# A change to a kernel

A Trainium2 kernel in raw Bass. Each change is traced through the code before it is run; then its result is given, and at the end why.

## The inputs

From the reference program:

~~~python
kernel_name = 'mk_perceiver_d1_seqx_r2_0ea943'
~~~

The reference program's inputs, by name, type and shape:

~~~text
x: float32 [2, 512, 512]
ctx_2048: float32 [2, 8192, 1024]
mask_BxS2_if0: int32 [2, 8192]
L0_xattn_W_in: float32 [512, 512]
L0_xattn_b_in: float32 [512]
L0_xattn_g_res: float32 [512]
L0_xattn_g_init: float32 [1024]
L0_attn_w_qkv: float32 [512, 1536]
L0_attn_b_qkv: float32 [1536]
L0_attn_w_out: float32 [512, 512]
L0_attn_b_out: float32 [512]
L0_ffn_Wg: float32 [512, 8]
L0_ffn_W1: float32 [8, 512, 1024]
L0_ffn_b1: float32 [8, 1024]
L0_ffn_W2: float32 [8, 1024, 512]
L0_ffn_b2: float32 [8, 512]
~~~

## The kernel

This version passes the check below. Parts that the changes do not touch are left out, as marked.

~~~python
import math
from contextlib import ExitStack
import concourse.bass as bass
from concourse import mybir
F32 = mybir.dt.float32
F32R = mybir.dt.float32r
BF16 = mybir.dt.bfloat16
I32 = mybir.dt.int32
U32 = mybir.dt.uint32
ALU = mybir.AluOpType
ACT = mybir.ActivationFunctionType
AX = mybir.AxisListType
P = 128
B, L, D = 2, 512, 512
T = B * L
NT = T // P
LT = L // P
DC = D // P
# ... lines 19 to 21 left out
HEADS, HD = D // 32, 32
# ... lines 23 to 27 left out
ORDER = [b * (L // P) + i for b in range(B) for i in range(AROWS // P)] + \
        [b * (L // P) + i for b in range(B) for i in range(AROWS // P, L // P)]
E, H = 8, 1024
HC = H // P
# ... lines 32 to 35 left out
SLOT_TILES = 2 * T // P + E - 1
FULL_TILES = 2 * T // P
LATE = SLOT_TILES - FULL_TILES
TC = SLOT_TILES + 1
WQ = 4
WCOLS = DC * H + HC * D
QCOLS = WCOLS // WQ
def perceiver_layer(nc, x_in, ctx_in, lens_in, w_in, b_in, g_res, g_init, w_qkv, b_qkv, w_out, b_out,
                    w_gate, w1, b1, w2, b2, out):
    x_rows = x_in.rearrange("b (i p) d -> p (b i) d", p=P)
    with ExitStack() as ctx:
        def sem(name):
            return ctx.enter_context(nc.semaphore(name))
# ... lines 49 to 51 left out
        banks = [t[:] for t in banks_lo] + [head_banks[:, h, :] for h in range(4)] + [t[:] for t in banks_hi]
        BASE = 16512
        K = 1024
        def place(name, shape, dtype, at):
            return nc.alloc_sbuf_tensor_at(name, shape, dtype, offset=BASE + at)
        x_res = place("x_res", [P, NT, D], F32, 0)
        SMALL, RAW, MID, BIG = 16 * K, 27 * K, 43 * K, 79 * K
# ... lines 59 to 68 left out
        ident = small("ident", [P, P], F32)
        before = small("before", [P, P], F32)
# ... lines 71 to 90 left out
        patches = place("patches", [P, B * LT, D], F32, BIG + 32 * K)
        decay = place("decay", [P, B * LT, L], F32, BIG + 48 * K)
        w_in_sb = place("w_in_sb", [P, DC, D], F32, BIG + 64 * K)
        w_inT_hi = place("w_inT_hi", [P, DC, D], F32R, BIG + 72 * K)
        w_inT_lo = [place(f"w_inT_lo{k}", [P, D], F32R, at) for k, at in
# ... lines 96 to 98 left out
        hn = place("hn", [P, 2, D], F32, BIG + 84 * K)
# ... lines 100 to 108 left out
        plug = place("plug", [P, B, L], F32, BIG + 103 * K)
        ones_f = place("ones_f", [P, L], F32, BIG + 107 * K)
        gap = place("gap", [P, 2, L], F32, BIG + 109 * K)
        blocks = place("blocks", [16, B, 16, 32], BF16, BIG + 113 * K)
        b_in_row = place("b_in_row", [P, D], F32, BIG + 126 * K)
        g_init_row = place("g_init_row", [P, D], F32, BIG + 117 * K)
# ... lines 115 to 118 left out
        wq_raw = [place(f"wq_raw{k}", [P, 3 * D], F32, at) for k, at in
                  enumerate((RAW, RAW + 6 * K, MID + 24 * K, MID + 30 * K))]
        b_v_row = small("b_v_row", [P, D], F32)
        b_out_row = small("b_out_row", [P, D], F32)
# ... lines 123 to 126 left out
        wq_hi = place("wq_hi", [P, DC, 3 * D], F32R, BIG)
        wq_lo = place("wq_lo", [P, DC, 3 * D], F32R, BIG + 88 * K)
        xn = place("xn", [P, 2, D], F32, BIG + 24 * K)
# ... lines 130 to 142 left out
        w_out_sb = place("w_out_sb", [P, DC, D], F32, MID + 16 * K)
        w_out_hi = [place(f"w_out_hi{k}", [P, D], F32R, BIG + at * K) for k, at in enumerate((32, 34, 124, 126))]
        w_out_lo = place("w_out_lo", [P, DC, D], F32R, MID + 16 * K)
        v_sb = place("v_sb", [P, B * AT, D], F32, MID + 24 * K)
        w_gate_sb = small("w_gate_sb", [P, DC, E], F32)
        x3 = place("x3", [P, 2, D], F32, MID + 24 * K)
# ... lines 149 to 205 left out
        tile_used = small("tile_used", [1, TC], I32)
        late_count = small("late_count", [1, LATE], I32)
        slot_token = small("slot_token", [P, TC], I32)
        slot_add = small("slot_add", [P, TC], I32)
        late_scrap = small("late_scrap", [1, LATE, 8], F32)
# ... lines 211 to 215 left out
        x_gath = place("x_gath", [P, 2, D], F32, MID + 32 * K)
        xT_hi = place("xT_hi", [P, DC, P], F32R, MID)
        xT_lo = place("xT_lo", [P, DC, P], F32R, MID + 2 * K)
        h_sb = place("h_sb", [P, H], F32, MID + 4 * K)
        hT_hi = place("hT_hi", [P, HC, P], F32R, MID + 8 * K)
        hT_lo = place("hT_lo", [P, HC, P], F32R, MID + 12 * K)
        b1_row = place("b1_row", [P, 2, H], F32, MID + 16 * K)
        b2_row = place("b2_row", [P, 2, D], F32, MID + 24 * K)
        y_sb = place("y_sb", [P, 2, D], F32, MID + 28 * K)
        y_late = place("y_late", [P, LATE, D], F32, 0)
        w_hi = place("w_hi", [P, 2 * WCOLS], F32R, BIG)
        w_lo = place("w_lo", [P, 2 * WCOLS], F32R, BIG + 64 * K)
        x3_dram = nc.dram_tensor("x3_rows", (T + P, D), F32, kind="Internal").ap()
        sum_dram = nc.dram_tensor("sum_rows", (T + (LATE + 1) * P, D), F32, kind="Internal").ap()
# ... lines 230 to 259 left out
        out_stored = [sem("out_stored0"), sem("out_stored1")]
# ... lines 261 to 266 left out
        scores_asked, scores_cast, scored = sem("scores_asked"), sem("scores_cast"), sem("scored")
        raw_loaded, hi_split, lo_split = sem("raw_loaded"), sem("hi_split"), sem("lo_split")
        raw_loaded = [raw_loaded, sem("raw_loaded1")]
        b1_loaded = [sem("b1_loaded0"), sem("b1_loaded1")]
        b2_loaded = [sem("b2_loaded0"), sem("b2_loaded1")]
        picked, gathered = sem("picked"), [sem("gathered0"), sem("gathered1")]
        xg_turned, xT_hi_ready, xT_lo_ready, up_done, h_ready, h_turned2, hT_hi_ready, hT_lo_ready, down_done = (
            sem(n) for n in ("xg_turned", "xT_hi_ready", "xT_lo_ready", "up_done", "h_ready", "h_turned2",
                             "hT_hi_ready", "hT_lo_ready", "down_done"))
        y_added, y_scaled = sem("y_added"), sem("y_scaled")
        y_stored = [sem("y_stored0"), sem("y_stored1")]
        x2_stored = sem("x2_stored")
# ... lines 279 to 285 stand in the diff
            def __init__(self, eng, done):
                self.eng, self.done, self.count = eng, done, 0
            def step(self, ins):
                ins.then_inc(self.done, 1)
                self.count += 1
            def join(self):
                self.eng.wait_ge(self.done, self.count)
            def then(self, ins):
                self.step(ins)
                self.join()
        def unit_bank(b, u):
            return (0, 1, 6)[((2 * DC + AT) * b + u) % 3]
        def group_of(n):
            return n // (NWIN * DC), n // NWIN % DC, n % NWIN
# ... lines 300 to 309 stand in the diff
            for k in range(LATE):
                count = eng.value_load(late_count[0:1, bass.ds(k, 1)], min_val=16, max_val=32)
                eng.nop(nofuse=True)
                eng.wait_ge(late_stored[k], count)
                eng.nop(nofuse=True)
        @block.sync
        def _(sp):
            def w_quarter(e, q):
                if q < 2:
                    return w1[bass.ds(e, 1), q * 2 * P:(q + 1) * 2 * P, :].rearrange("a (k p) n -> p (a k) n", p=P)
                return w2[bass.ds(e, 1), (q - 2) * 4 * P:(q - 1) * 4 * P, :].rearrange("a (k p) n -> p (a k) n", p=P)
            def load_quarter(e, q):
                n = H if q < 2 else D
# ... lines 323 to 329 left out
            for b in range(B):
                sp.dma_start(ctx_sb[:, b * LT:(b + 1) * LT, :],
                             ctx_in[b, 0:L, :].rearrange("(k p) d -> p k d", p=P)).then_inc(ctx_loaded[b], 16)
# ... lines 333 to 338 left out
            for i in range(NT):
                sp.wait_ge(x2_ready, i + 1)
                sp.dma_start(sum_dram[i * P:(i + 1) * P, :], x_res[:, i, :]).then_inc(x2_stored, 16)
                sp.wait_ge(x3_ready, i + 1)
                sp.dma_start(x3_dram[i * P:(i + 1) * P, :], x3[:, i % 2, :]).then_inc(x3_stored[i % 2], 16)
                if i == 0:
                    for k in range(LATE + 1):
                        sp.dma_start(sum_dram[T + k * P:T + (k + 1) * P, :], x_res[:, 0, :]).then_inc(x2_stored, 16)
                    sp.dma_start(x3_dram[T:T + P, :], x_res[:, 0, :]).then_inc(x2_stored, 16)
                if i in (1, 2, 6, 7):
                    n = (1, 2, 6, 7).index(i)
                    sp.wait_ge(hi_split, n + 1)
                    sp.wait_ge(lo_split, n + 1)
                    load_quarter((n + 2) // WQ, (n + 2) % WQ)
            def load_b1(t, r, first=False):
# ... lines 354 to 365 stand in the diff
                load = sp.value_load(tile_loads[0:1, bass.ds(t, 1)], min_val=0, max_val=1)
                e = sp.value_load(tile_next[0:1, bass.ds(t, 1)], min_val=0, max_val=E - 1)
                e_after = sp.value_load(tile_after[0:1, bass.ds(t, 1)], min_val=0, max_val=E - 1)
                sp.wait_ge(hi_split, WQ * t + WQ)
                sp.wait_ge(lo_split, WQ * t + WQ)
                sp.nop(nofuse=True)
                with sp.If(load == 1):
                    for q in range(WQ):
                        sp.wait_ge(hi_split, WQ * t + WQ + q + 1)
                        sp.wait_ge(lo_split, WQ * t + WQ + q + 1)
                        load_quarter(e if q < 2 else e_after, q % 2 + 2 if q < 2 else q - 2)
                with sp.Else():
                    for q in range(2):
                        sp.sem_inc(raw_loaded[q], 32)
                sp.nop(nofuse=True)
            sp.wait_ge(tables_ready, 1)
            for r in range(2):
                sp.wait_ge(x3_stored[r], 16 * NT // 2)
            load_b1(0, 0, True)
            load_b2(0, 0, True)
            def tile(t, r, first=False):
                load_b1(t + 1, 1 - r, first)
# ... lines 388 to 402 stand in the diff
            sp.wait_ge(out_stored[1], 16)
        @block.gpsimd
        def _(pool):
            pool.memset(ident[:], 0.0).then_inc(consts, 1)
            pool.memset(before[:], 1.0).then_inc(consts, 1)
            pool.memset(ones_bf[:], 1.0).then_inc(consts, 1)
            pool.memset(lnb[:], LOGP).then_inc(consts, 1)
            pool.memset(ones_f[:], 1.0).then_inc(consts, 1)
            pool.memset(diag16[:], 0.0).then_inc(consts, 1)
            pool.wait_ge(consts, 6)
            pool.affine_select(out=ident[:], in_=ident[:], compare_op=ALU.not_equal, fill=1.0, base=0,
# ... lines 414 to 448 left out
            pool.iota(late_place[:], [[1, TC]], base=-(FULL_TILES - 1), channel_multiplier=0, **exact).then_inc(route_consts, 1)
            for k in range(LATE):
# ... lines 451 to 453 left out
            def gather(t, r, first=False):
                if not first:
                    pool.wait_ge(xg_turned, t - 1)
                pool.tensor_copy(gather_at[r][:], slot_token[:, bass.ds(t, 1)]).then_inc(picked, 1)
                pool.wait_ge(picked, t + 1)
                pool.nop(nofuse=True)
                pool.indirect_dma_start(out=x_gath[:, r, :], out_offset=None, in_=x3_dram,
                                        in_offset=bass.IndirectOffsetOnAxis(ap=gather_at[r][:].bitcast(U32), axis=0)
                                        ).then_inc(gathered[r], 16)
            def pick_score(t, r, first=False):
                if not first:
                    pool.wait_ge(y_scaled, t - 1)
                pool.tensor_copy(score_col[:, r:r + 1], slot_score[:, bass.ds(t, 1)]).then_inc(score_picked, 1)
            def add_rows(t, r, first=False):
                pool.wait_ge(y_scaled, t + 1)
                pool.tensor_copy(add_at[r][:], slot_add[:, bass.ds(t, 1)]).then_inc(placed, 1)
                pool.wait_ge(placed, t + 1)
                if not first:
                    pool.wait_ge(y_stored[1 - r], 16 * (t // 2 + r))
                pool.nop(nofuse=True)
                pool.indirect_dma_start(out=sum_dram, out_offset=bass.IndirectOffsetOnAxis(ap=add_at[r][:].bitcast(U32), axis=0),
                                        in_=y_sb[:, r, :], in_offset=None, compute_op=ALU.add).then_inc(y_stored[r], 16)
            pool.wait_ge(routed, 1)
            pool.wait_ge(x2_stored, 16 * (NT + LATE + 2))
            for r in range(2):
                pool.wait_ge(x3_stored[r], 16 * NT // 2)
            gather(0, 0, True)
            gather(1, 1, True)
            pool.wait_ge(scored, 1)
            pick_score(0, 0, True)
            pick_score(1, 1, True)
# ... lines 485 to 490 stand in the diff
                for r in range(2):
                    gather(2 * j + r, r)
                    pick_score(2 * j + r - 1, 1 - r)
                    add_rows(2 * j + r - 3, 1 - r)
            def late_gather(t):
                pool.wait_ge(xg_turned, t - 1)
                pool.indirect_dma_start(out=x_gath[:, t % 2, :], out_offset=None, in_=x3_dram,
                                        in_offset=bass.IndirectOffsetOnAxis(ap=slot_token[:, t:t + 1].bitcast(U32), axis=0)
# ... lines 499 to 504 stand in the diff
                if k > 0:
                    pool.wait_ge(late_stored[k - 1], before_it)
                    pool.nop(nofuse=True)
                else:
                    for r in range(2):
                        pool.wait_ge(y_stored[r], 16 * (FULL_TILES // 2))
                pool.indirect_dma_start(out=sum_dram, out_offset=bass.IndirectOffsetOnAxis(ap=slot_add[:, t:t + 1].bitcast(U32), axis=0),
                                        in_=y_late[:, k, :], in_offset=None, compute_op=ALU.add).then_inc(late_stored[k], 16)
            pool.wait_ge(late_ready, 1)
            for t in range(FULL_TILES, FULL_TILES + 3):
                late_gather(t)
                if t == FULL_TILES:
                    pick_score(t - 1, 1)
                add_rows(t - 3, (t - 3) % 2)
            for t in range(FULL_TILES + 3, SLOT_TILES):
                late_gather(t)
                late_add(t - 3 - FULL_TILES)
            for k in range(LATE - 3, LATE):
                late_add(k)
        @block.scalar
        def _(act):
            act.dma_start(b_in_row[:], b_in.partition_broadcast(P)).then_inc(rows_loaded, 16)
            act.dma_start(g_init_row[:], g_init[0:D].partition_broadcast(P)).then_inc(rows_loaded, 16)
            act.dma_start(g_res_col[:], g_res.rearrange("(k p) -> p k", p=P), allow_slow_non_contiguous=True).then_inc(rows_loaded, 16)
            act.dma_start(b_qk_col[:], b_qkv[0:2 * D].rearrange("(k p) -> p k", p=P),
                          allow_slow_non_contiguous=True).then_inc(cols_loaded, 16)
            act.dma_start(w_gate_sb[:], w_gate.rearrange("(k p) e -> p k e", p=P)).then_inc(gate_loaded, 16)
            act.dma_start(b_v_row[:], b_qkv[2 * D:3 * D].partition_broadcast(P)).then_inc(cols_loaded, 16)
# ... lines 533 to 570 left out
            def scale_ctx(first, end):
                act.wait_ge(ctx_scale, 1)
                for i in ORDER[first:end]:
                    act.activation(patches[:, i, :], ctx_sb[:, i, 0:D], ACT.Copy,
# ... lines 575 to 650 left out
            def split_hi(base, q, n):
                act.wait_ge(raw_loaded[q % 2], 16 * (2 * n + q // 2) + 16)
                act.activation(w_hi[:, bass.ds(base + q * QCOLS, QCOLS)], w_raw[:, q % 2, :], ACT.Copy).then_inc(hi_split, 1)
# ... lines 654 to 666 left out
            def take_x(t, r):
                act.wait_ge(xg_turned, t + 1)
                act.activation(xT_hi[:].rearrange("p k t -> p (k t)"), banks[5], ACT.Copy).then_inc(xT_hi_ready, 1)
            def take_h(t):
                act.wait_ge(h_turned2, t + 1)
                for a in range(2):
                    last = act.activation(hT_hi[:, 4 * a:4 * a + 4, :].rearrange("p k t -> p (k t)"), banks[2 + a],
                                          ACT.Relu)
                last.then_inc(hT_hi_ready, 1)
            def give_late(t):
                k = t - FULL_TILES
                act.wait_ge(y_added, t + 1)
                act.wait_ge(scored, 1)
                act.activation(y_late[:, k, :], y_late[:, k, :], ACT.Copy, scale=slot_score[:, t:t + 1]).then_inc(y_scaled, 1)
            def give_y(t, r):
                if isinstance(t, int) and t >= FULL_TILES:
                    return give_late(t)
# ... lines 684 to 693 stand in the diff
                    split_next(1)
                    if not last:
                        take_x(t + 1, 1 - r)
                    if not first:
                        give_y(t - 1, 1 - r)
# ... lines 699 to 711 stand in the diff
                    split_hi(base, q, t + 1)
                act.wait_ge(hi_split, WQ * t + WQ)
                act.nop(nofuse=True)
                with act.If(load == 1):
                    base = act.snap((e % 2) * WCOLS)
# ... lines 717 to 729 stand in the diff
            with act.Fori(0, FULL_TILES // 2 - 1) as j:
# ... lines 731 to 741 stand in the diff
            dve.wait_ge(consts, 6)
            dve.wait_ge(lens_loaded, 16)
            own.then(dve.tensor_copy(lens_f[:], lens_i[:].rearrange("p b j -> p (b j)")))
            for b in range(B):
                dve.tensor_tensor_scan(within[:, b, :], ones_f[:, 0:NJ], lens_f[:, b * NJ:(b + 1) * NJ], 0.0,
                                       ALU.mult, ALU.add).then_inc(lens_scanned, 1)
            for i in range(NT):
                if i % LT == 0:
                    dve.wait_ge(x_loaded[i // LT], 16)
                own.step(dve.bn_stats(bn[:, i, :], x_res[:, i, :]))
            own.join()
# ... lines 753 to 762 left out
            own.then(dve.tensor_scalar(wrap[:], bidx[:], 0.0, float(L), ALU.is_lt, ALU.mult))
# ... lines 764 to 906 left out
            def split_lo(base, q, n):
                dve.wait_ge(raw_loaded[q % 2], 16 * (2 * n + q // 2) + 16)
                dve.wait_ge(hi_split, WQ * n + q + 1)
                dve.tensor_tensor(w_lo[:, bass.ds(base + q * QCOLS, QCOLS)], w_raw[:, q % 2, :],
                                  w_hi[:, bass.ds(base + q * QCOLS, QCOLS)].bitcast(F32), ALU.subtract).then_inc(lo_split, 1)
# ... lines 912 to 954 left out
            down = down8[:].unsqueeze(1).to_broadcast([P, NT, E])
            for c in range(2):
                own.then(dve.tensor_reduce(top[c][:], logit[:], AX.X, ALU.max))
                own.then(dve.tensor_tensor(eq[:], logit[:], over_e(top[c][:]), ALU.is_equal))
                own.then(dve.tensor_tensor(eq[:], eq[:], down, ALU.mult))
                own.then(dve.tensor_reduce(rank_key[:], eq[:], AX.X, ALU.max))
                own.then(dve.tensor_tensor(pick[:, c], down, over_e(rank_key[:]), ALU.is_equal))
# ... lines 962 to 969 left out
            dve.sem_inc(ranks_asked, 1)
# ... lines 971 to 983 left out
            own.step(dve.tensor_scalar(pad_row[:, 0:1], token_row[:], float(T), None, ALU.add))
            own.step(dve.tensor_scalar(pad_row[:, 1:2], token_row[:], -1.0, float(-T), ALU.mult, ALU.add))
# ... lines 986 to 1002 left out
            dve.sem_inc(casts_ready, 1)
# ... lines 1004 to 1011 left out
            own.then(dve.tensor_scalar(tile_used[:], tile_e[0:1, :], float(E), None, ALU.is_lt))
# ... lines 1013 to 1020 left out
            dve.sem_inc(tables_ready, 1)
            own.step(dve.tensor_scalar(late_count[:], tile_used[:, FULL_TILES:SLOT_TILES], 16, 16, ALU.mult, ALU.add))
            own.step(dve.tensor_scalar(late_place[:], late_place[:], 0.0, float(P), ALU.max, ALU.mult))
            own.join()
            dve.sem_inc(late_ready, 1)
            own.then(dve.scalar_tensor_tensor(pad_shift[:], slot_token[:], float(T), late_place[:], ALU.is_ge, ALU.mult))
            dve.tensor_tensor(slot_add[:], pad_shift[:], slot_token[:], ALU.add).then_inc(adds_placed, 1)
            left = score[:].rearrange("p c i -> p (c i)")
            for n in range(3):
                own.then(dve.tensor_copy(score_part[n][:], left))
                if n < 2:
                    own.then(dve.tensor_tensor(score_left[n][:], left, score_part[n][:], ALU.subtract))
                    left = score_left[n][:]
# ... lines 1034 to 1037 left out
            dve.sem_inc(scores_asked, 1)
# ... lines 1039 to 1042 left out
            def take_x(t):
                dve.wait_ge(xT_hi_ready, t + 1)
                dve.tensor_tensor(xT_lo[:].rearrange("p k t -> p (k t)"), banks[5],
                                  xT_hi[:].rearrange("p k t -> p (k t)").bitcast(F32), ALU.subtract).then_inc(xT_lo_ready, 1)
            def take_h(t, r):
                dve.wait_ge(up_done, t + 1)
                dve.wait_ge(b1_loaded[r], 16 * (t // 2) + 16)
                for a in range(2):
                    last = dve.tensor_tensor(h_sb[:, a * 512:(a + 1) * 512], banks[a],
                                             b1_row[:, r, a * 512:(a + 1) * 512], ALU.add)
                last.then_inc(h_ready, 1)
            def take_hT(t):
                dve.wait_ge(hT_hi_ready, t + 1)
                for a in range(2):
                    last = dve.scalar_tensor_tensor(hT_lo[:, 4 * a:4 * a + 4, :].rearrange("p k t -> p (k t)"),
                                                    banks[2 + a], 0.0,
                                                    hT_hi[:, 4 * a:4 * a + 4, :].rearrange("p k t -> p (k t)").bitcast(F32),
                                                    ALU.max, ALU.subtract)
                last.then_inc(hT_lo_ready, 1)
            def take_y(t, r, first=False):
# ... lines 1063 to 1077 stand in the diff
                    split_next(1)
                    take_h(t, r)
                    if not last:
                        take_x(t + 1)
                    if not begin:
                        take_y(t - 1, 1 - r, first)
# ... lines 1084 to 1099 stand in the diff
                    split_lo(base, q, t + 1)
                dve.wait_ge(lo_split, WQ * t + WQ)
                dve.nop(nofuse=True)
                with dve.If(load == 1):
                    base = dve.snap((e % 2) * WCOLS)
# ... lines 1105 to 1117 stand in the diff
            tile(1, 1, first=True)
            tile(2, 0, first=True)
            with dve.Fori(1, FULL_TILES // 2 - 1) as j:
# ... lines 1121 to 1129 stand in the diff
            pe.wait_ge(lens_scanned, 2)
            pe.matmul(banks[0][:, 0:B], before[:], within[:, :, NJ - 1], start=True, stop=True).then_inc(prefix_done, 1)
            pe.wait_ge(w_in_loaded, 16)
            for k in range(DC):
                for j in range(DC):
                    last = pe.transpose(banks[(1, 2, 5, 6)[k]][:, j * P:(j + 1) * P], w_in_sb[:, j, k * P:(k + 1) * P], ident[:])
                last.then_inc(w_in_turned, 1)
            def turn_h(n):
                pe.wait_ge(normed, n + 1)
                if n >= 2:
                    pe.wait_ge(hnT_lo_ready, n - 1)
                for k in range(DC):
                    last = pe.transpose(banks[3 + n % 2][:, k * P:(k + 1) * P], hn[:, n % 2, k * P:(k + 1) * P], ident[:])
# ... lines 1143 to 1162 left out
            def turn_xn(m):
# ... lines 1164 to 1168 left out
                for k in range(DC):
                    last = pe.transpose(banks[3 + m % 2][:, k * P:(k + 1) * P], xn[:, m % 2, k * P:(k + 1) * P], ident[:])
# ... lines 1171 to 1224 left out
            def project_v(b, i):
                m = b * AT + i
                free_unit_bank(b, 2 * DC + i)
                for k in range(DC):
                    for n, (w, xt) in enumerate(part_pairs):
                        last = pe.matmul(banks[unit_bank(b, 2 * DC + i)], xt[:, k, m * P:(m + 1) * P],
                                         w[:, k, 2 * D:3 * D], start=(k == 0 and n == 0), stop=(k == DC - 1 and n == 2))
# ... lines 1232 to 1244 left out
            def turn_max(b):
# ... lines 1246 to 1248 left out
                for q in range(2):
                    last = pe.transpose(banks[7][:, q * P:(q + 1) * P],
                                        max_row[:, b, q].rearrange("p h s x -> p (h s x)"), ident[:])
# ... lines 1252 to 1303 left out
            def turn_x3(i):
# ... lines 1305 to 1307 left out
                for k in range(DC):
                    last = pe.transpose(banks[3 + i % 2][:, k * P:(k + 1) * P], x3[:, i % 2, k * P:(k + 1) * P], ident[:])
# ... lines 1310 to 1338 left out
            pe.matmul(banks[7][:, 0:(NT + 1) * E], ones_bf[:], earlier.rearrange("p i e -> p (i e)"), start=True,
                      stop=False)
            pe.matmul(banks[7][:, 0:NT * E], before_bf[:], chosen.rearrange("p i e -> p (i e)"), start=False,
                      stop=True).then_inc(ranked, 1)
            pe.wait_ge(casts_ready, 1)
            for n in range(2 * NT):
                last = pe.matmul(banks[6][:, 0:3 * TC], lo_hot[:, n, :], cast_token[:, n].rearrange("p a t -> p (a t)"),
                                 start=(n == 0), stop=(n == 2 * NT - 1))
            last.then_inc(cast_done, 1)
            def cast_scores():
                pe.wait_ge(scores_asked, 1)
                for n in range(2 * NT):
# ... lines 1351 to 1447 stand in the diff
            up(0, True)
            turn_x(1, 1)
            turn_hidden(0, True)
            tile(1, 1, first=True)
            tile(2, 0)
            with pe.Fori(1, FULL_TILES // 2 - 1) as j:
# ... lines 1454 to 1462 stand in the diff
        'L0_ffn_W2', 'L0_ffn_b2']
def kernel(**inputs):
    import numpy as _np
    import concourse.bacc as _bacc
    from concourse import mybir as _mybir
    from concourse.bass_utils import run_bass_kernel_spmd as _run
    nc = _bacc.Bacc("TRN2", target_bir_lowering=False, num_devices=1)
    arrays, args = {}, []
    for name in _INS:
        a = _np.ascontiguousarray(inputs[name])
        arrays[f"in_{name}_dram"] = a
        args.append(nc.dram_tensor(f"in_{name}_dram", a.shape, _mybir.dt.from_np(a.dtype), kind="ExternalInput").ap())
    args.append(nc.dram_tensor("out_0_dram", (B, L, D), _mybir.dt.float32, kind="ExternalOutput").ap())
# ... lines 1476 to 1478 left out
~~~

## The check

Each version is built for the chip and then run in the instruction-level simulator with its race detector on. The run must end, and the outputs must be finite and agree with the reference within bounds. A version can fail by a data race, a semaphore race, a deadlock, NaN or inf, wrong values, a read of memory that it has not written, or a refusal by the build. The simulator fills memory that was never written with NaN and refuses most reads of bytes that still belong to an earlier tile.

## Change 1, to the kernel above

~~~diff
--- before.py
+++ after.py
@@ -279,7 +279,7 @@
         gate_loaded, score_picked = sem("gate_loaded"), sem("score_picked")
         down_half = sem("down_half")
         placed = sem("placed")
-        adds_placed, late_ready = sem("adds_placed"), sem("late_ready")
+        adds_placed, late_ready, late_cleared = sem("adds_placed"), sem("late_ready"), sem("late_cleared")
         late_stored = [sem(f"late_stored{k}") for k in range(LATE)]
         block = ctx.enter_context(nc.Block())
         class Steps:
@@ -300,10 +300,10 @@
         def out_slot(n):
             b, g, w = group_of(n)
             return 4 * (NWIN * b + w) + g
-        def pass_on(eng, count, n):
+        def pass_on(eng, count, n, by):
             eng.wait_ge(count, n)
             eng.nop(nofuse=True)
-            eng.sem_inc(count, 1)
+            eng.sem_inc(count, by)
         def wait_for_filled(eng):
             for r in range(2):
                 eng.wait_ge(y_stored[r], 16 * (FULL_TILES // 2))
@@ -354,12 +354,18 @@
                 e = sp.value_load(tile_expert[0:1, bass.ds(t, 1)], min_val=0, max_val=E - 1)
                 if not first:
                     sp.wait_ge(h_ready, t - 1)
+                if isinstance(t, int) and t > FULL_TILES:
+                    sp.nop(nofuse=True)
+                    sp.wait_ge(b1_loaded[r], 16 * (t // 2))
                 sp.dma_start(b1_row[:, r, :], b1[bass.ds(e, 1), :].rearrange("a n -> (a n)").partition_broadcast(P)
                              ).then_inc(b1_loaded[r], 16)
             def load_b2(t, r, first=False):
                 e = sp.value_load(tile_expert[0:1, bass.ds(t, 1)], min_val=0, max_val=E - 1)
                 if not first:
                     sp.wait_ge(y_added, t - 1)
+                if isinstance(t, int) and t > FULL_TILES:
+                    sp.nop(nofuse=True)
+                    sp.wait_ge(b2_loaded[r], 16 * (t // 2))
                 sp.dma_start(b2_row[:, r, :], b2[bass.ds(e, 1), :].rearrange("a n -> (a n)").partition_broadcast(P)
                              ).then_inc(b2_loaded[r], 16)
             def load_next_expert(t):
@@ -388,15 +394,17 @@
                 load_next_expert(t)
                 load_b2(t + 1, 1 - r, first)
             tile(0, 0, first=True)
-            with sp.Fori(0, (SLOT_TILES - 3) // 2) as j:
+            with sp.Fori(0, FULL_TILES // 2 - 1) as j:
                 for r in (1, 0):
                     tile(2 * j + 2 - r, r)
-            tile(SLOT_TILES - 2, 1)
+            for t in range(FULL_TILES - 1, SLOT_TILES - 1):
+                tile(t, t % 2)
             load_next_expert(SLOT_TILES - 1)
             for q in range(2):
                 sp.wait_ge(raw_loaded[q], 32 * SLOT_TILES + 48)
-            wait_for_filled(sp)
-            sp.dma_start(out[0], sum_dram[0:L, :]).then_inc(out_stored[0], 16)
+            for r in range(2):
+                sp.wait_ge(b1_loaded[r], 16 * ((SLOT_TILES + 1 - r) // 2))
+                sp.wait_ge(b2_loaded[r], 16 * ((SLOT_TILES + 1 - r) // 2))
             for k in range(LATE):
                 sp.wait_ge(late_stored[k], 32)
             sp.wait_ge(out_stored[0], 16)
@@ -485,6 +493,8 @@
             gather(2, 0)
             gather(3, 1)
             pick_score(2, 0)
+            for k in range(LATE):
+                pool.memset(y_late[:, k, :], 0.0).then_inc(late_cleared, 1)
             pool.wait_ge(adds_placed, 1)
             add_rows(0, 0, True)
             with pool.Fori(2, FULL_TILES // 2) as j:
@@ -499,6 +509,7 @@
                                         ).then_inc(gathered[t % 2], 16)
             def late_add(k):
                 t = FULL_TILES + k
+                pool.wait_ge(late_cleared, LATE)
                 if k > 0:
                     before_it = pool.value_load(late_count[0:1, bass.ds(k, 1)], min_val=16, max_val=32)
                 pool.wait_ge(y_scaled, t + 1)
@@ -684,10 +695,8 @@
                 act.wait_ge(y_added, t + 1)
                 act.wait_ge(score_picked, t + 1)
                 act.activation(y_sb[:, r, :], y_sb[:, r, :], ACT.Copy, scale=score_col[:, r:r + 1]).then_inc(y_scaled, 1)
-            def tile(t, r, first=False, last=False, spare=False):
+            def tile(t, r, first=False, last=False):
                 load = act.value_load(tile_loads[0:1, bass.ds(t, 1)], min_val=0, max_val=1)
-                if spare:
-                    used = act.value_load(tile_used[0:1, bass.ds(t, 1)], min_val=0, max_val=1)
                 e = act.value_load(tile_next[0:1, bass.ds(t, 1)], min_val=0, max_val=E - 1)
                 def work(split_next):
                     split_next(0)
@@ -699,13 +708,6 @@
                     take_h(t)
                     split_next(2)
                     split_next(3)
-                def pass_tile():
-                    if not last:
-                        act.wait_ge(xg_turned, t + 2)
-                        pass_on(act, xT_hi_ready, t + 1)
-                    give_y(t - 1, 1 - r)
-                    act.wait_ge(h_turned2, t + 1)
-                    pass_on(act, hT_hi_ready, t)
                 def split(q):
                     if not first:
                         act.wait_ge((up_done, up_done, down_half, down_done)[q], t)
@@ -717,13 +719,25 @@
                     work(split)
                 with act.Else():
                     act.sem_inc(hi_split, WQ)
-                    if spare:
-                        with act.If(used == 1):
-                            work(lambda q: None)
-                        with act.Else():
-                            pass_tile()
+                    work(lambda q: None)
+                act.nop(nofuse=True)
+            def late_tiles(t):
+                used = act.value_load(tile_used[0:1, bass.ds(t, 1)], min_val=0, max_val=1)
+                act.nop(nofuse=True)
+                with act.If(used == 1):
+                    tile(t, t % 2, last=(t == SLOT_TILES - 1))
+                    if t + 1 < SLOT_TILES:
+                        late_tiles(t + 1)
                     else:
-                        work(lambda q: None)
+                        give_y(t, t % 2)
+                with act.Else():
+                    left = SLOT_TILES - t
+                    give_y(t - 1, 1 - t % 2)
+                    pass_on(act, hi_split, WQ * t + WQ, WQ * left)
+                    if left > 1:
+                        pass_on(act, xT_hi_ready, t + 1, left - 1)
+                    pass_on(act, hT_hi_ready, t, left)
+                    pass_on(act, y_scaled, t, left)
                 act.nop(nofuse=True)
             take_x(0, 0)
             tile(0, 0, first=True)
@@ -731,11 +745,10 @@
                 for r in (1, 0):
                     tile(2 * j + 2 - r, r)
             tile(FULL_TILES - 1, 1)
-            for t in range(FULL_TILES, SLOT_TILES):
-                tile(t, t % 2, last=(t == SLOT_TILES - 1), spare=True)
-            give_y(SLOT_TILES - 1, 0)
+            late_tiles(FULL_TILES)
             wait_for_filled(act)
-            act.dma_start(out[1], sum_dram[L:T, :]).then_inc(out_stored[1], 16)
+            for b in range(B):
+                act.dma_start(out[b], sum_dram[b * L:(b + 1) * L, :]).then_inc(out_stored[b], 16)
         @block.vector
         def _(dve):
             own = Steps(dve, vector_step)
@@ -1063,15 +1076,14 @@
                 dve.wait_ge(down_done, t + 1)
                 dve.wait_ge(b2_loaded[r], 16 * (t // 2) + 16)
                 if isinstance(t, int) and t >= FULL_TILES:
+                    dve.wait_ge(late_cleared, LATE)
                     dve.tensor_tensor(y_late[:, t - FULL_TILES, :], banks[4], b2_row[:, r, :], ALU.add).then_inc(y_added, 1)
                     return
                 if not first:
                     dve.wait_ge(y_stored[r], 16 * (t // 2))
                 dve.tensor_tensor(y_sb[:, r, :], banks[4], b2_row[:, r, :], ALU.add).then_inc(y_added, 1)
-            def tile(t, r, first=False, last=False, begin=False, spare=False):
+            def tile(t, r, first=False, last=False, begin=False):
                 load = dve.value_load(tile_loads[0:1, bass.ds(t, 1)], min_val=0, max_val=1)
-                if spare:
-                    used = dve.value_load(tile_used[0:1, bass.ds(t, 1)], min_val=0, max_val=1)
                 e = dve.value_load(tile_next[0:1, bass.ds(t, 1)], min_val=0, max_val=E - 1)
                 def work(split_next):
                     split_next(0)
@@ -1084,16 +1096,6 @@
                     take_hT(t)
                     split_next(2)
                     split_next(3)
-                def pass_tile():
-                    dve.wait_ge(up_done, t + 1)
-                    dve.wait_ge(b1_loaded[r], 16 * (t // 2) + 16)
-                    pass_on(dve, h_ready, t)
-                    if not last:
-                        dve.wait_ge(xT_hi_ready, t + 2)
-                        pass_on(dve, xT_lo_ready, t + 1)
-                    take_y(t - 1, 1 - r, first)
-                    dve.wait_ge(hT_hi_ready, t + 1)
-                    pass_on(dve, hT_lo_ready, t)
                 def split(q):
                     if not begin:
                         dve.wait_ge((up_done, up_done, down_half, down_done)[q], t)
@@ -1105,13 +1107,26 @@
                     work(split)
                 with dve.Else():
                     dve.sem_inc(lo_split, WQ)
-                    if spare:
-                        with dve.If(used == 1):
-                            work(lambda q: None)
-                        with dve.Else():
-                            pass_tile()
+                    work(lambda q: None)
+                dve.nop(nofuse=True)
+            def late_tiles(t):
+                used = dve.value_load(tile_used[0:1, bass.ds(t, 1)], min_val=0, max_val=1)
+                dve.nop(nofuse=True)
+                with dve.If(used == 1):
+                    tile(t, t % 2, last=(t == SLOT_TILES - 1))
+                    if t + 1 < SLOT_TILES:
+                        late_tiles(t + 1)
                     else:
-                        work(lambda q: None)
+                        take_y(t, t % 2)
+                with dve.Else():
+                    left = SLOT_TILES - t
+                    take_y(t - 1, 1 - t % 2)
+                    pass_on(dve, lo_split, WQ * t + WQ, WQ * left)
+                    if left > 1:
+                        pass_on(dve, xT_lo_ready, t + 1, left - 1)
+                    pass_on(dve, h_ready, t, left)
+                    pass_on(dve, hT_lo_ready, t, left)
+                    pass_on(dve, y_added, t, left)
                 dve.nop(nofuse=True)
             take_x(0)
             tile(0, 0, begin=True)
@@ -1121,9 +1136,7 @@
                 for r in (1, 0):
                     tile(2 * j + 2 - r, r)
             tile(FULL_TILES - 1, 1)
-            for t in range(FULL_TILES, SLOT_TILES):
-                tile(t, t % 2, last=(t == SLOT_TILES - 1), spare=True)
-            take_y(SLOT_TILES - 1, 0)
+            late_tiles(FULL_TILES)
         @block.tensor
         def _(pe):
             pe.wait_ge(consts2, 6)
@@ -1351,97 +1364,83 @@
                     last = pe.matmul(banks[7][:, 0:3 * TC], lo_hot[:, n, :], cast_score[:, n].rearrange("p a t -> p (a t)"),
                                      start=(n == 0), stop=(n == 2 * NT - 1))
                 last.then_inc(scores_cast, 1)
-            def when_used(used, done, n, products, skipped):
-                pe.wait_ge(done, n)
-                pe.nop(nofuse=True)
-                with pe.If(used == 1):
-                    products()
-                with pe.Else():
-                    for count in skipped:
-                        pe.sem_inc(count, 1)
-                pe.nop(nofuse=True)
-            def turn_x(t, r, first=False, used=None):
+            def turn_x(t, r, first=False):
                 pe.wait_ge(gathered[r], 16 * (t // 2) + 16)
                 if not first:
                     pe.wait_ge(xT_lo_ready, t)
-                def turns():
-                    for k in range(DC):
-                        last = pe.transpose(banks[5][:, k * P:(k + 1) * P], x_gath[:, r, k * P:(k + 1) * P], ident[:])
-                    last.then_inc(xg_turned, 1)
-                if used is None:
-                    turns()
-                else:
-                    when_used(used, xg_turned, t, turns, (xg_turned,))
-            def is_used(t):
-                return pe.value_load(tile_used[0:1, bass.ds(t, 1)], min_val=0, max_val=1)
-            def up(t, first=False, used=None):
+                for k in range(DC):
+                    last = pe.transpose(banks[5][:, k * P:(k + 1) * P], x_gath[:, r, k * P:(k + 1) * P], ident[:])
+                last.then_inc(xg_turned, 1)
+            def up(t, first=False):
                 s = 0 if first else half_of(t)
                 pe.wait_ge(xT_lo_ready, t + 1)
                 if not first:
                     pe.wait_ge(h_ready, t)
-                def products():
-                    for k in range(DC):
-                        if k % 2 == 0:
-                            pe.wait_ge(hi_split, WQ * t + 1 + k // 2)
-                            pe.wait_ge(lo_split, WQ * t + 1 + k // 2)
-                        for x_part, w_parts in ((xT_hi, (w_hi, w_lo)), (xT_lo, (w_hi,))):
-                            for a in range(2):
-                                for w in w_parts:
-                                    last = pe.matmul(banks[a], x_part[:, k, :],
-                                                     w[:, bass.ds(s + k * H + a * 512, 512)],
-                                                     start=(k == 0 and x_part is xT_hi and w is w_hi),
-                                                     stop=(k == DC - 1 and x_part is xT_lo))
-                    last.then_inc(up_done, 1)
-                if used is None:
-                    products()
-                else:
-                    when_used(used, up_done, t, products, (up_done,))
-            def down(t, first=False, spare=False):
-                used = is_used(t) if spare else None
+                for k in range(DC):
+                    if k % 2 == 0:
+                        pe.wait_ge(hi_split, WQ * t + 1 + k // 2)
+                        pe.wait_ge(lo_split, WQ * t + 1 + k // 2)
+                    for x_part, w_parts in ((xT_hi, (w_hi, w_lo)), (xT_lo, (w_hi,))):
+                        for a in range(2):
+                            for w in w_parts:
+                                last = pe.matmul(banks[a], x_part[:, k, :],
+                                                 w[:, bass.ds(s + k * H + a * 512, 512)],
+                                                 start=(k == 0 and x_part is xT_hi and w is w_hi),
+                                                 stop=(k == DC - 1 and x_part is xT_lo))
+                last.then_inc(up_done, 1)
+            def down(t, first=False):
                 s = half_of(t)
                 pe.wait_ge(hT_lo_ready, t + 1)
                 if not first:
                     pe.wait_ge(y_added, t)
-                def products():
-                    for k in range(HC):
-                        if k % 4 == 0:
-                            pe.wait_ge(hi_split, WQ * t + 3 + k // 4)
-                            pe.wait_ge(lo_split, WQ * t + 3 + k // 4)
-                        for h_part, w_parts in ((hT_hi, (w_hi, w_lo)), (hT_lo, (w_hi,))):
-                            for w in w_parts:
-                                last = pe.matmul(banks[4], h_part[:, k, :], w[:, bass.ds(s + DC * H + k * D, D)],
-                                                 start=(k == 0 and h_part is hT_hi and w is w_hi),
-                                                 stop=(k == HC - 1 and h_part is hT_lo))
-                        if k == HC // 2 - 1:
-                            last.then_inc(down_half, 1)
-                    last.then_inc(down_done, 1)
-                if spare:
-                    when_used(used, down_done, t, products, (down_half, down_done))
-                else:
-                    products()
-            def turn_hidden(t, first=False, used=None):
+                for k in range(HC):
+                    if k % 4 == 0:
+                        pe.wait_ge(hi_split, WQ * t + 3 + k // 4)
+                        pe.wait_ge(lo_split, WQ * t + 3 + k // 4)
+                    for h_part, w_parts in ((hT_hi, (w_hi, w_lo)), (hT_lo, (w_hi,))):
+                        for w in w_parts:
+                            last = pe.matmul(banks[4], h_part[:, k, :], w[:, bass.ds(s + DC * H + k * D, D)],
+                                             start=(k == 0 and h_part is hT_hi and w is w_hi),
+                                             stop=(k == HC - 1 and h_part is hT_lo))
+                    if k == HC // 2 - 1:
+                        last.then_inc(down_half, 1)
+                last.then_inc(down_done, 1)
+            def turn_hidden(t, first=False):
                 pe.wait_ge(h_ready, t + 1)
                 if not first:
                     pe.wait_ge(hT_lo_ready, t)
-                def turns():
-                    for k in range(HC):
-                        last = pe.transpose(banks[2 + k // 4][:, k % 4 * P:(k % 4 + 1) * P], h_sb[:, k * P:(k + 1) * P],
-                                            ident[:])
-                    last.then_inc(h_turned2, 1)
-                if used is None:
-                    turns()
-                else:
-                    when_used(used, h_turned2, t, turns, (h_turned2,))
+                for k in range(HC):
+                    last = pe.transpose(banks[2 + k // 4][:, k % 4 * P:(k % 4 + 1) * P], h_sb[:, k * P:(k + 1) * P],
+                                        ident[:])
+                last.then_inc(h_turned2, 1)
             def half_of(t):
                 e = pe.value_load(tile_expert[0:1, bass.ds(t, 1)], min_val=0, max_val=E - 1)
                 return pe.snap((e % 2) * WCOLS)
-            def tile(t, r, first=False, last=False, spare=False, spare_before=False):
-                used = is_used(t) if spare else None
-                up(t, used=used)
+            def tile(t, r, first=False, last=False):
+                up(t)
                 if not last:
-                    turn_x(t + 1, 1 - r, used=used)
-                down(t - 1, first, spare_before)
-                turn_hidden(t, used=used)
+                    turn_x(t + 1, 1 - r)
+                down(t - 1, first)
+                turn_hidden(t)
+            def late_tiles(t):
+                used = pe.value_load(tile_used[0:1, bass.ds(t, 1)], min_val=0, max_val=1)
+                pe.nop(nofuse=True)
+                with pe.If(used == 1):
+                    tile(t, t % 2, last=(t == SLOT_TILES - 1))
+                    if t + 1 < SLOT_TILES:
+                        late_tiles(t + 1)
+                    else:
+                        down(t)
+                with pe.Else():
+                    left = SLOT_TILES - t
+                    down(t - 1)
+                    pass_on(pe, up_done, t, left)
+                    if left > 1:
+                        pass_on(pe, xg_turned, t + 1, left - 1)
+                    pass_on(pe, h_turned2, t, left)
+                    pass_on(pe, down_half, t, left)
+                    pass_on(pe, down_done, t, left)
+                pe.nop(nofuse=True)
             pe.wait_ge(tables_ready, 1)
             cast_scores()
             turn_x(0, 0, True)
@@ -1454,9 +1453,7 @@
                 for r in (1, 0):
                     tile(2 * j + 2 - r, r)
             tile(FULL_TILES - 1, 1)
-            for t in range(FULL_TILES, SLOT_TILES):
-                tile(t, t % 2, last=(t == SLOT_TILES - 1), spare=True, spare_before=(t > FULL_TILES))
-            down(SLOT_TILES - 1, spare=True)
+            late_tiles(FULL_TILES)
     return nc
 _INS = ['x', 'ctx_2048', 'mask_BxS2_if0', 'L0_xattn_W_in', 'L0_xattn_b_in', 'L0_xattn_g_res', 'L0_xattn_g_init',
         'L0_attn_w_qkv', 'L0_attn_b_qkv', 'L0_attn_w_out', 'L0_attn_b_out', 'L0_ffn_Wg', 'L0_ffn_W1', 'L0_ffn_b1',
~~~

### Trace

1. Hunks in order.
 - A new semaphore, `late_cleared`.
 - `pass_on` takes an amount `by`.
 - SP: `load_b1` and `load_b2` wait on their own `b1_loaded[r]` or `b2_loaded[r]` when `t > FULL_TILES`. The loop is cut at tile 14, then tiles 15 to 21 run in Python. The end waits on both bias semaphores, and the store of `out[0]` moves away.
 - Pool: seven memsets of `y_late`, and `late_add` waits `late_cleared`.
 - Scalar: `pass_tile` goes, nested `late_tiles` comes with bulk increments, and both output stores are issued here.
 - Vector: the same shape, and `take_y` waits `late_cleared`.
 - Tensor: `when_used` goes. `turn_x`, `up`, `down` and `turn_hidden` become unconditional, and `late_tiles` is added.

2. Constants: T = 1024, NT = 8, FULL_TILES = 16, E = 8, SLOT_TILES = 23, LATE = 7, TC = 24. Call the first unused tile u, from 16 to 22, or none if all 23 are used. Its value depends on the routed data.

3. Do the bulk counts end where per-tile counts ended? Take u = 19, left = 4.
 - Tensor: tile 18 has run `turn_x(19)`, so `xg_turned` is 20; `pass_on(pe, xg_turned, t + 1, left - 1)` adds 3, giving 23. `up_done` is 19 plus 4 = 23. `down(18)` brings `down_half` and `down_done` to 19, then each gets 4.
 - Scalar: tile 18 has raised the count for tile 19, so `hi_split` is 80 = 4·19+4; adding 16 gives 96. `xT_hi_ready` goes 20 to 23, `hT_hi_ready` 19 to 23, and `y_scaled` is 19 after `give_y(18)`, then 23.
 - Vector: `lo_split` 80 to 96, `xT_lo_ready` 20 to 23, and `h_ready`, `hT_lo_ready`, `y_added` 19 to 23.
 At u = 22, left = 1, the `if left > 1` guard skips the turned counts, already 23. At u = 16, `xg_turned` goes 17 to 23. With every tile used, the trailing `down(22)`, `take_y(22)` and `give_y(22)` close the pipeline. All counts agree.

4. Can the bulk branches deadlock? Each `pass_on` waits a count made by its own engine. The only cross-engine work first is `down(u-1)`, which needs `hT_lo_ready` u; `take_y(u-1)`, which needs `down_done` u; and `give_y(u-1)`, which needs `y_added` u. That is a chain PE, Vector, Scalar with no return. SP's wait for `32 * SLOT_TILES + 48` is still fed by `load_next_expert(0..22)`. No cycle.

5. SP loop: `Fori(0, 7)` covers tiles 1 to 14, then 15 to 21, so loads reach 22. End counts: r = 0 has loads 0, 2, ..., 22, which is 12 = 24//2; r = 1 has 11 = 23//2.

6. Bias rows with early `h_ready`: at u = 16, `load_b1(18, 0)` waits `h_ready` 17, which the bulk increment supplies while load 16 may be in flight, because `take_h(16)` never waits for it. The added `sp.wait_ge(b1_loaded[r], 16 * (t // 2))` asks 144 = nine loads (0 to 16) and orders the two writes. Load 17 follows `h_ready` 16, a real `take_h(15)`. The b2 rows follow the same arithmetic.

7. `y_late` sits at offset 0, 14 KiB inside `x_res`. Does the memset overtake readers of `x_res`? The pool has passed `x2_stored` at 16·17 and both `x3_stored`, so the DMA reads printed are complete. Any compute reader in unprinted lines cannot be seen, but x3 is made before those stores. SBUF memset on this engine is legal. Vector writes only after `dve.wait_ge(late_cleared, LATE)`, all seven increments, and `late_add` waits the same count. Unused tiles therefore add zeros rather than stale bytes.

8. Output stores: `wait_for_filled(act)` precedes both, and SP waits `out_stored` of each. `late_stored` at 16 or 32 per tile depends partly on lines 451 to 453, which are left out; that arrangement is unchanged.

9. Removed waits. The old unused tile still ran `pe.wait_ge(gathered[r], 16 * (t // 2) + 16)` before `when_used` bumped `xg_turned`. Thus `xg_turned` at t+1 always meant gather t had landed. In the new Else branch no such wait exists: the bulk increment waits only for `xg_turned` u+1, covering gathers through u.

10. Who relies on that? `late_gather(t)` has one wait, `pool.wait_ge(xg_turned, t - 1)`, then writes `x_gath[:, t % 2, :]`. Run u = 19.
 - Gather 20 waits 19 and writes slot 0.
 - Gather 21 waits 20 and writes slot 1.
 - `xg_turned` jumps from 20 to 23 without gather 20's completion.
 - Gather 22 waits 21, met by the jump, and writes slot 0 again.
 Both 20 and 22 write the same 2 KiB per partition. At u = 16 the pairs are 17/19, 18/20, 19/21 and 20/22.

11. Does anything between order them? `late_add(1)` and `late_add(2)` wait `y_scaled`, `late_stored` and `late_cleared`; `add_rows` waits `y_stored` and `placed`. None names `gathered`. Both are pool-queue DMAs, but the Trainium skill's DMA page says descriptors in one queue start in order, yet an earlier write may be unfinished when a later one completes, and that nothing orders different engines. Only the completion semaphore would order these, and nobody waits on it. The matching hazard on the bias rows received an explicit wait; this one did not.

12. How often is it met? A pair u+1, u+3 needs u+3 ≤ 22, so u ≤ 19. With evenly spread remainders over eight experts the used count centres on 20, where only gathers 21 and 22 go unread and they use different slots. The data decide it. Whatever u ≤ 21 is, at least one gather is still unwaited at the end of the kernel, since SP's final waits name only b1, b2, raw, late and out.

13. Would values suffer? No reader of `x_gath` follows u, so the race changes no output; only the race detector would object.

14. Ranking: counts, biases, zeroed rows and outputs hold. The open place is the unordered pair of gathers into one `x_gath` slot, reached when at least four late tiles go unused. The forecast is a data race there, with real doubt because the routed count may be 20 or more.

Verdict before the run: it fails with a data race (chance of passing: 42 in 100).

### Result

The version passed the check.

## Why change 1 passed

A near version failed with a data race:

~~~text
RaceCondition: Single-core race (core 0)
WRITE(b1_row_206) without proper synchronization with prior op WRITE(b1_row_206) that updates b1_loaded1 to 160, but this WRITE only waited on b1_loaded1 >= 144. Both are SDMA packets (numbered per (queue, engine) ring, over the whole run, in the order their producers registered them): prior is packets on HWDGE queue of SP (qSPDynamicHW) engines 0,1,2,3,4,5,6,7,8,9,10,11,12,13,14,15 (#108 on engine 0); current is packets on HWDGE queue of SP (qSPDynamicHW) engines 0,1,2,3,4,5,6,7,8,9,10,11,12,13,14,15 (#112 on engine 0): same ring (engine 0), but no packet from #108 up to (not including) #112  [cut]
[cut]
~~~

From that version to this one (the hunks that bear on the fault; 5 others are left out):

~~~diff
--- before.py
+++ after.py
@@ -355,4 +355,7 @@
                 if not first:
                     sp.wait_ge(h_ready, t - 1)
+                if isinstance(t, int) and t > FULL_TILES:
+                    sp.nop(nofuse=True)
+                    sp.wait_ge(b1_loaded[r], 16 * (t // 2))
                 sp.dma_start(b1_row[:, r, :], b1[bass.ds(e, 1), :].rearrange("a n -> (a n)").partition_broadcast(P)
                              ).then_inc(b1_loaded[r], 16)
@@ -361,4 +364,7 @@
                 if not first:
                     sp.wait_ge(y_added, t - 1)
+                if isinstance(t, int) and t > FULL_TILES:
+                    sp.nop(nofuse=True)
+                    sp.wait_ge(b2_loaded[r], 16 * (t // 2))
                 sp.dma_start(b2_row[:, r, :], b2[bass.ds(e, 1), :].rearrange("a n -> (a n)").partition_broadcast(P)
                              ).then_inc(b2_loaded[r], 16)
~~~

The place that nearly broke is the bias row reload after the bulk increments. An unused tile runs no `take_h`, so `pass_on(dve, h_ready, t, left)` raises `h_ready` with nobody waiting on `b1_loaded`.

The near run shows it. `b1_loaded1` reaches 160 with the tenth odd load, tile 19, so the blamed write is likely load 21, whose known wait is 144, from tile 17. Had the first unused tile been 18 or earlier, an earlier pair such as 18/20 would be expected first; so it is likely 19. There `h_ready` jumps from 19 to 23, and load 21's wait for 20 says nothing of load 19.

The new `sp.wait_ge(b1_loaded[r], 16 * (t // 2))` asks 16·10 = 160 for load 21. The matching line does the same for `b2_row`.

The old kernel needed no such line: `pass_tile` waited on `b1_loaded[r]` before `pass_on(dve, h_ready, t)`.

The rule that a bare rewrite needs the earlier DMA's completion comes from the message and the Trainium skill's DMA page. That page also says a semaphore increment lands only after every earlier write of that engine.

On a chip. No chip run of this version is shown, and a pass in the simulator leaves that open.

The trace in hindsight. The forecast was wrong. Step 11 failed: it held that nothing orders gathers 20 and 22 because "None names `gathered`". It used half of the DMA page's ordering rule and left out the strongly ordered semaphore write.

With tile 19 first unused, the pool issues gather 20, `late_add(1)`, gather 21, `late_add(2)`, gather 22. In `late_add(2)`, `pool.wait_ge(late_stored[k - 1], before_it)` waits on `late_stored[1]`. Tile 18 is used, so `before_it` is 32. SP waits for 32 on each `late_stored`, and the add supplies only 16, so 32 most likely includes the add; what supplies the other 16 is not in the printed lines. That add follows gather 20 on the same queue, and all 16 engines post its increments, so gather 20 has landed. This could be traced for each first unused tile.

Where tile 18 is already unused, the wait is 16 and this argument does not close pair 20/22; no run shown settles that case.

Step 12's closing claim is also false: SP's final `sp.wait_ge(late_stored[k], 32)` covers adds issued after the last gather. Step 12's estimate of 20 used tiles was a guess.

To carry over. When a skipped tile's counts are raised in bulk, check each buffer reload for a wait that the skipped work used to make. Before calling two DMA writes unordered, check whether a later DMA on the same queue and engines was waited for in full between them.
